# A change to a kernel

A Trainium2 kernel in Tile. Each change is traced through the code before it is run; then its result is given, and at the end why.

## The inputs

The reference program's inputs, by name, type and shape:

~~~text
x: float32 [1, 256, 256, 128]
L0_conv_mask: float32 [1, 256, 256]
L0_conv_ln_w: float32 [128]
L0_conv_ln_b: float32 [128]
L0_conv_w_tri: float32 [128, 4]
L0_conv_w_q: float32 [128, 128]
L0_conv_w_k: float32 [128, 128]
L0_conv_w_v: float32 [128, 128]
L0_conv_w_g: float32 [128, 128]
L0_conv_b_g: float32 [128]
L0_conv_w_o: float32 [128, 128]
L0_conv_b_o: float32 [128]
L1_conv_Wa1: float32 [128, 16]
L1_conv_ba1: float32 [16]
L1_conv_Wa2: float32 [128, 16]
L1_conv_ba2: float32 [16]
L1_conv_Wb1: float32 [128, 16]
L1_conv_bb1: float32 [16]
L1_conv_Wb2: float32 [128, 16]
L1_conv_bb2: float32 [16]
L1_conv_ln2_g: float32 [16]
L1_conv_ln2_b: float32 [16]
L1_conv_Wg: float32 [128, 128]
L1_conv_bg: float32 [128]
L1_conv_Wz: float32 [16, 128]
L1_conv_bz: float32 [128]
L2_conv_ln_in_w: float32 [128]
L2_conv_ln_in_b: float32 [128]
L2_conv_Wga: float32 [128, 128]
L2_conv_bga: float32 [128]
L2_conv_Wla: float32 [128, 128]
L2_conv_bla: float32 [128]
L2_conv_Wgb: float32 [128, 128]
L2_conv_bgb: float32 [128]
L2_conv_Wlb: float32 [128, 128]
L2_conv_blb: float32 [128]
L2_conv_ln_o_w: float32 [128]
L2_conv_ln_o_b: float32 [128]
L2_conv_Wgo: float32 [128, 128]
L2_conv_bgo: float32 [128]
L2_conv_Wlo: float32 [128, 128]
L2_conv_blo: float32 [128]
L3_conv_w1: float32 [1, 9, 128, 1]
L3_conv_b1: float32 [1]
L3_conv_w2: float32 [1, 9, 128, 128]
L3_conv_b2: float32 [128]
~~~

## The kernel

This version passes the check below. Parts that the changes do not touch are left out, as marked.

~~~python
from contextlib import ExitStack
from functools import partial
import concourse.bass as bass
import concourse.tile as tile
from concourse import library_config, mybir
from concourse.masks import make_identity
from concourse._compat import with_exitstack
F32 = mybir.dt.float32
AF = mybir.ActivationFunctionType
ALU = mybir.AluOpType
AX = mybir.AxisListType
DRAM = bass.MemoryType.DRAM
PSUM = bass.MemoryType.PSUM
P = 128
N = 256
D = 128
T = N * N
SC = 2048
NSC = T // SC
CK = 512
# ... lines 21 to 25 left out
TAPS = 9
@with_exitstack
def kernel_body(ctx: ExitStack, tc: tile.TileContext, a: dict, out: bass.AP):
    nc = tc.nc
    x_tok = a["x"].rearrange("b i j d -> (b i j) d")
    out_tok = out.rearrange("b i j d -> (b i j) d")
    dram = ctx.enter_context(tc.tile_pool(name="dram", bufs=1, space=DRAM))
# ... lines 33 to 49 left out
    NP = N + 8
# ... lines 51 to 54 left out
    tD = dram.tile([1, (N + 2) * NP], F32, name="tD")
# ... lines 56 to 121 left out
    W2 = ("ga", "la", "gb", "lb", "go", "lo")
# ... lines 123 to 144 left out
    kcol = const.tile([P, 3], F32, name="kcol")
# ... lines 146 to 149 left out
    def gn_part(stats, lo, hi, name):
        mv = const.tile([P, 2], F32, name=name)
        nc.vector.bn_aggr(mv, stats[:, lo:hi, :].rearrange("p n s -> p (n s)"))
# ... lines 153 to 162 left out
    def gn_groups(mv, name):
        with tc.tile_pool(name=name + "_ps", bufs=1, space=PSUM, reuse_waits="tile") as ps, tc.tile_pool(name=name + "_sb", bufs=1, reuse_waits="tile") as sb:
            pm = ps.tile([P, 1], F32, name=name + "_pm")
            nc.tensor.matmul(pm, lhsT=gmat, rhs=mv[:, 0:1], start=True, stop=True)
            mean = const.tile([P, 1], F32, name=name + "_mean")
            nc.vector.tensor_copy(mean, pm)
# ... lines 169 to 195 left out
    with tc.tile_pool(name="x0", bufs=1, reuse_waits="tile") as xres, tc.tile_pool(name="p0", bufs=3, reuse_waits="tile") as sb:
        held = {s: xres.tile([P, SC], F32, name=f"x0_{s}") for s in range(RES, NSC)}
        with tc.tile_pool(name="p0ps", bufs=3, space=PSUM, reuse_waits="tile") as ps, tc.tile_pool(name="f0ps", bufs=2, space=PSUM, reuse_waits="tile") as fps, tc.tile_pool(name="f0", bufs=1, reuse_waits="tile") as wk, tc.manual_schedule():
# ... lines 199 to 205 left out
            def folds():
# ... lines 207 to 235 left out
                pb = fps.tile([P, 1], F32, name="f1_z", tag="f0")
                nc.tensor.matmul(pb, lhsT=wz0, rhs=ln2b, start=True, stop=True)
                nc.vector.tensor_scalar(wz4, wz4, g4, None, ALU.mult)
                yield
                nc.vector.tensor_add(bz, pb, bz0)
# ... lines 241 to 254 left out
                for lo, hi in ((0, 4), (4, 6)):
                    pc = fps.tile([P, (hi - lo) * D], F32, name="f0_pc2", tag="f0")
                    nc.tensor.matmul(
                        pc, lhsT=cen, rhs=w2[:, lo:hi, :].rearrange("p w d -> p (w d)"), start=True, stop=True
                    )
                    yield
                    nc.vector.tensor_copy(w2[:, lo:hi, :].rearrange("p w d -> p (w d)"), pc)
# ... lines 262 to 267 left out
                nc.vector.tensor_scalar(kcol[:, 0:1], b2, -1.0, None, ALU.mult)
                nc.vector.scalar_tensor_tensor(kcol[:, 1:2], pk, -1.0, b2, ALU.mult, ALU.subtract)
                nc.vector.scalar_tensor_tensor(kcol[:, 2:3], b2, 2.0, pk, ALU.mult, ALU.add)
# ... lines 271 to 275 left out
            for s in range(NSC):
                xt = xts.pop(s)
                xc = held[s] if s in held else sb.tile([P, SC], F32, name="p0_xc", tag="xs")
# ... lines 279 to 305 left out
        def fetch():
            if to_load:
                s = to_load.pop(0)
                loaded[s] = sb.tile([P, SC], F32, name="p1_xc", tag="xs")
                nc.sync.dma_start(loaded[s], xT[:, s * SC : (s + 1) * SC])
        def keep():
            if to_store:
                s = to_store.pop(0)
# ... lines 314 to 344 left out
        with tc.tile_pool(name="p1", bufs=2, reuse_waits="tile") as wk_sb, tc.tile_pool(name="p1ps", bufs=4, space=PSUM, reuse_waits="tile") as ps, tc.tile_pool(name="p1pe", bufs=1, space=PSUM, reuse_waits="tile") as psE:
# ... lines 346 to 351 left out
            with tc.manual_schedule():
# ... lines 353 to 355 left out
                for i, s in enumerate(order):
# ... lines 357 to 365 left out
                    sums.append((s, sq))
# ... lines 367 to 375 left out
                    for c in range(4):
                        store = partial(store_pair, s, c, tr)
                        if c == 3 or i == NSC - 2 and c == 2 or i == NSC - 1 and c > 0:
                            late.append(store)
                        else:
                            store(nc.gpsimd)
                    while len(sums) > (i < NSC - 1):
                        j, sq = sums.pop(0)
# ... lines 384 to 403 left out
    with tc.tile_pool(name="p2e", bufs=6, reuse_waits="tile") as eb, tc.tile_pool(name="p2c", bufs=1, reuse_waits="tile") as cs:
        triT = cs.tile([P, NH, 2, N], F32, name="triT")
        with tc.tile_pool(name="p2", bufs=2, reuse_waits="tile") as sb, tc.tile_pool(name="p2S", bufs=2, space=PSUM, reuse_waits="tile") as psS, tc.tile_pool(name="p2z", bufs=1, space=PSUM, reuse_waits="tile") as psZ, tc.tile_pool(name="p2M", bufs=3, space=PSUM, reuse_waits="tile") as psM, ExitStack() as by_hand:
# ... lines 407 to 434 left out
            def project(g, what, c):
                t = groups[g]
                cs_ = slice(c * CK, (c + 1) * CK)
                pm = psM.tile([P, CK], F32, name="p2_mm")
                if what == "v":
                    for k in range(4):
                        b = c * 4 + k
                        nc.tensor.matmul(
                            pm[:, k * D : (k + 1) * D], lhsT=t["xn"][:, b * P : (b + 1) * P], rhs=wf[:, 2 * D : 3 * D],
                            start=True, stop=True,
                        )
                    nc.vector.tensor_tensor(
                        t["v"][:, c * 4 : c * 4 + 4, :], pm.rearrange("p (k d) -> p k d", d=D), cv, ALU.add
# ... lines 448 to 450 left out
                nc.tensor.matmul(pm, lhsT=w, rhs=t["xn"][:, cs_], start=True, stop=True)
                if what == "q":
                    nc.scalar.activation(t["q"][:, cs_], pm, AF.Identity, bias=cq, scale=qscale)
                elif what == "k":
                    nc.scalar.activation(t["k"][:, cs_], pm, AF.Identity, bias=cqkg[:, 1:2])
                else:
                    nc.scalar.activation(t["g"][:, cs_], pm, AF.Tanh, bias=bgh, scale=0.5)
# ... lines 458 to 484 left out
            def attend(i0):
                g, r0_ = divmod(i0, G)
                t = groups[g]
                t["o"] = psM.tile([P, 2, N], F32, name="p2_o", tag="p2_mm")
# ... lines 489 to 499 left out
                for r in (r0_, r0_ + 1):
                    _, es = rows.pop(g * G + r)
# ... lines 502 to 538 left out
            def output(g, c):
                t = groups[g]
                x1 = t["x"][:, c * CK : (c + 1) * CK]
                pd = psM.tile([P, CK], F32, name="p2_mm")
# ... lines 543 to 581 left out
            def turn_pair(h):
                pt = psM.tile([P, 2, N], F32, name="p2i_t", tag="p2_mm")
# ... lines 584 to 603 left out
            for j in range(2 * NG + 5):
# ... lines 605 to 611 left out
                if j == 20:
# ... lines 613 to 626 left out
                    nc.sync.dma_start(
                        tD[:, NP : 2 * NP].rearrange("o (a w) -> o a w", w=8),
# ... lines 629 to 672 left out
    slots = [x1_scope.enter_context(tc.tile_pool(name=f"x1_{i}", bufs=1, reuse_waits="tile")) for i in range(SLOTS)]
    xs = {}
    def load1(s, slot):
        xs[s] = slots[slot].tile([P, SC], F32, name="x1", tag="x1")
        nc.sync.dma_start(xs[s], x1T[:, s * SC : (s + 1) * SC])
# ... lines 678 to 681 left out
    with tc.tile_pool(name="chk", bufs=1, reuse_waits="tile") as sb, tc.tile_pool(name="chkps", bufs=1, space=PSUM, reuse_waits="tile") as ps:
# ... lines 683 to 690 left out
    with tc.If(again > 0):
# ... lines 692 to 697 left out
        for s in order1[:FIRST]:
            nc.sync.dma_start(xs[s], x1T[:, s * SC : (s + 1) * SC])
# ... lines 700 to 706 left out
    with tc.tile_pool(name="f1ps", bufs=1, space=PSUM, reuse_waits="tile") as ps:
        for w, wf_, ub, vb, n in ((u1, v1, ub1, vb1, "1"), (u2, v2, ub2, vb2, "2")):
            nc.vector.tensor_scalar(wf_, w, r1, None, ALU.mult)
            pb = ps.tile([P, 1], F32, name="f1_u" + n)
            for q in range(4):
                nc.tensor.matmul(pb[32 * q : 32 * q + 32, :], lhsT=wf_, rhs=m1, start=True, stop=True)
            nc.vector.tensor_tensor(vb, ub, pb, ALU.subtract)
        nc.vector.tensor_scalar(wgf, wg1, r1, None, ALU.mult)
        pb = ps.tile([P, 1], F32, name="f1_g")
        nc.tensor.matmul(pb, lhsT=wgf, rhs=m1, start=True, stop=True)
        nc.vector.tensor_tensor(bgf, bg1, pb, ALU.subtract)
# ... lines 718 to 721 left out
    with x1_scope:
        with tc.tile_pool(name="p3", bufs=3, reuse_waits="tile") as sb, tc.tile_pool(name="p3ps", bufs=3, space=PSUM, reuse_waits="tile") as ps, tc.manual_schedule():
            halves, done = [], []
            def close3():
                s, s1 = halves.pop(0)
                ab = sb.tile([P, CK], F32, name="p3_ab", bufs=12)
                nc.scalar.activation(ab, s1, AF.Sigmoid)
                done.append((s, ab))
            def store3():
                s, ab = done.pop(0)
# ... lines 732 to 734 left out
            for i, s in enumerate(order1):
                p1 = ps.tile([P, CK], F32, name="p3_1")
                p2 = ps.tile([P, CK], F32, name="p3_2")
                for pp, w in ((p1, v1), (p2, v2)):
                    for c in range(4):
                        nc.tensor.matmul(
                            pp[32 * c : 32 * c + 32, :], lhsT=w, rhs=xs[s][:, c * CK : (c + 1) * CK],
# ... lines 742 to 750 left out
                halves.append((s, s1))
# ... lines 752 to 757 left out
        with tc.tile_pool(name="z", bufs=2, reuse_waits="tile") as sb, tc.tile_pool(name="zps", bufs=3, space=PSUM, reuse_waits="tile") as ps, tc.manual_schedule():
# ... lines 759 to 782 left out
            at = turn_z(0)
            for k in range(16):
                nxt = turn_z(k + 1)
                pz = tri_multiply(nc, ps, at, AB[k // 2][1], k % 2).rearrange("p t n -> p (t n)")
                at = nxt
# ... lines 788 to 813 left out
        with tc.tile_pool(name="p4", bufs=3, reuse_waits="tile") as sb, tc.tile_pool(name="p4psg", bufs=2, space=PSUM, reuse_waits="tile") as psg, tc.tile_pool(name="p4psz", bufs=2, space=PSUM, reuse_waits="tile") as psz, tc.manual_schedule():
# ... lines 815 to 826 left out
            def gate4(i):
                if i < NSC:
                    xt = xs[order[i]]
# ... lines 830 to 842 left out
            def sum4():
                i = sums.pop(0)
                nc.scalar.activation(
                    junk, xs[order[i]], AF.Square, bias=c1neg, accum_out=qsum[:, i : i + 1]
# ... lines 847 to 852 left out
            for i, s in enumerate(order):
                xt = xs[s]
# ... lines 855 to 866 left out
                gt = gts.pop(i)
# ... lines 868 to 882 left out
                sums.append(i)
                if len(sums) > 1:
                    sum4()
                if i:
                    s_ = order[i - 1]
                    nc.sync.dma_start(x2T[:, s_ * SC : (s_ + 1) * SC], xs[s_])
# ... lines 889 to 895 left out
    x_pool = x_scope.enter_context(tc.tile_pool(name="x57", bufs=7, reuse_waits="tile"))
# ... lines 897 to 905 left out
    wf2 = const.tile([P, 5, D], F32, name="wf2")
    nc.vector.tensor_scalar(wf2, w2[:, 0:5, :], r2, None, ALU.mult)
# ... lines 908 to 914 left out
    with tc.tile_pool(name="f2", bufs=1, reuse_waits="tile") as sb, tc.tile_pool(name="f2ps", bufs=1, space=PSUM, reuse_waits="tile") as ps:
# ... lines 916 to 919 left out
        nc.tensor.matmul(pg, lhsT=wf2[:, 4, :], rhs=m2neg, start=True, stop=True)
        gcol = const.tile([P, 1], F32, name="gcol")
        nc.vector.tensor_copy(gcol, pg)
    H2 = 2 * CK
# ... lines 924 to 936 left out
    with tc.tile_pool(name="p5", bufs=2, reuse_waits="tile") as sb, tc.tile_pool(name="p5q", bufs=4, reuse_waits="tile") as sq_pool, tc.tile_pool(name="p5psX", bufs=1, space=PSUM, reuse_waits="tile") as psX, tc.tile_pool(name="p5psM", bufs=3, space=PSUM, reuse_waits="tile") as psM, tc.manual_schedule():
        xs, sqs, zns, vars_ = {}, {}, {}, {}
        def load5(s):
            if s < NSC:
                xs[s] = x_pool.tile([P, SC], F32, name="p5_x", tag="x")
                (nc.gpsimd if s < KB else nc.sync).dma_start(xs[s], x2T[:, s * SC : (s + 1) * SC])
        def square5(s):
            if s < NSC:
                sqs[s] = sq_pool.tile([P, SC], F32, name="p5_sq")
                nc.scalar.activation(sqs[s], xs[s], AF.Square, bias=mr2neg, scale=r2)
        def store_block(dram_row, lo, hi, t):
            by_c = dram_row.rearrange("o (s c t) -> c (o s) t", c=4, t=CK)
            for c in range(4):
                nc.sync.dma_start(by_c[c, lo:hi, :], t[32 * c + lo : 32 * c + hi, :])
        def sums5(lo, hi):
            st = psX.tile([P, 2, CK], F32, name="p5_st")
            for s in range(lo, hi):
                for i, (w, src) in enumerate(((slide2, xs[s]), (slide, sqs[s]))):
                    for c in range(4):
                        nc.tensor.matmul(
                            st[32 * c : 32 * c + 32, i, :], lhsT=w[:, 31 - s : 63 - s],
                            rhs=src[:, c * CK : (c + 1) * CK], start=(s == lo), stop=(s == hi - 1),
# ... lines 959 to 961 left out
            nc.scalar.activation(mean2, st[:, 0, :], AF.Square, bias=off2)
            var = sb.tile([P, CK], F32, name="p5_var")
            nc.vector.tensor_tensor(var, st[:, 1, :], mean2, ALU.subtract)
# ... lines 965 to 974 left out
        def factor5(b):
            v = vars_.pop(b)
# ... lines 977 to 984 left out
        def normalise5(s):
            if s < NSC:
                nc.vector.scalar_tensor_tensor(zns[s], xs[s], m2, zns[s], ALU.subtract, ALU.mult)
                del xs[s]
        def product5(s, i, h):
            pm = psM.tile([P, 2, CK], F32, name="p5_pm")
            for c in range(2):
                k = 2 * h + c
                nc.tensor.matmul(
                    pm[:, c, :], lhsT=wf2[:, i, :], rhs=zns[s][:, k * CK : (k + 1) * CK], start=True, stop=True
                )
            return pm.rearrange("p c t -> p (c t)")
# ... lines 997 to 1006 left out
        for h, rb in enumerate(broadcast_rows(psM, var, 0, "p5_pm", tag="p5_pm")):
            hs = slice(h * H2, (h + 1) * H2)
            nc.vector.scalar_tensor_tensor(zns[0][:, hs], xs[0][:, hs], m2, rb, ALU.subtract, ALU.mult)
        del xs[0]
# ... lines 1011 to 1015 left out
        for s in range(NSC):
# ... lines 1017 to 1021 left out
            for h in range(2):
                hs = slice(h * H2, (h + 1) * H2)
# ... lines 1024 to 1048 left out
        for s in gates:
            for h in range(2):
                nc.scalar.activation(
                    gates[s][:, h * H2 : (h + 1) * H2], product5(s, 4, h), AF.Sigmoid, bias=b2w[:, 4:5]
# ... lines 1053 to 1063 left out
    def row7(s):
        at = 32 * (s % 4)
        return rs2[at : at + 1, :]
# ... lines 1067 to 1076 left out
    with tc.tile_pool(name="p6", bufs=3, reuse_waits="tile") as sb, tc.tile_pool(name="p6ps", bufs=3, space=PSUM, reuse_waits="tile") as ps:
        nc.vector.memset(k1, 0.0)
        nc.gpsimd.memset(k2, 0.0)
        with tc.manual_schedule():
# ... lines 1081 to 1094 left out
            at = turn6(0)
            for c in range(D):
# ... lines 1097 to 1100 left out
                pz = tri_multiply(nc, ps, at, quads[q][1], c % 4).rearrange("p t n -> p (t n)")
                at = nxt
# ... lines 1103 to 1113 left out
    R = 8
    NR = N // R
    H = R // 2
    BW = NP // 8
    x3r = x3T.rearrange("d (h w) -> d h w", w=N)
    xs9 = {}
    def load9(s, own=None, queue=nc.sync):
        if s < NR:
            if s % 9 not in (6, 7):
                xs9[s] = x_pool.tile([P, R, N], F32, name="p9_x", tag="x")
            else:
                xs9[s] = own.tile([P, R, N], F32, name="p9_x")
            queue.dma_start(xs9[s], x3r[:, s * R : (s + 1) * R, :])
    g1 = const.tile([P, NSC + 1], F32, name="g1")
    g2 = const.tile([P, NSC + 1], F32, name="g2")
    with tc.tile_pool(name="p7", bufs=2, reuse_waits="tile") as sb, tc.tile_pool(name="p7psX", bufs=2, space=PSUM, reuse_waits="tile") as psX, tc.tile_pool(name="p7psM", bufs=2, space=PSUM, reuse_waits="tile") as psM, tc.manual_schedule():
# ... lines 1130 to 1139 left out
        def normalise_k(s, h):
            if s < NSC:
                hs = slice(h * H2, (h + 1) * H2)
# ... lines 1143 to 1147 left out
        def product7(src, w, h):
            pm = psM.tile([P, 2, CK], F32, name="p7_pm")
            for c in range(2):
                k = 2 * h + c
                nc.tensor.matmul(pm[:, c, :], lhsT=w, rhs=src[:, k * CK : (k + 1) * CK], start=True, stop=True)
            return pm.rearrange("p c t -> p (c t)")
        def gate7(s, h):
            if s < NSC and s not in gates:
                hs = slice(h * H2, (h + 1) * H2)
                if h == 0:
                    gts[s] = sb.tile([P, SC], F32, name="p7_g", bufs=5)
                pg = product7(xs7[s], wf2[:, 4, :], h)
                zg = gts[s][:, hs]
                nc.vector.scalar_tensor_tensor(zg, pg, gcol, rbs[s][:, hs], ALU.add, ALU.mult)
                nc.scalar.activation(zg, zg, AF.Sigmoid, bias=b2w[:, 4:5])
        def sums7(x, junk, i):
            nc.scalar.activation(junk, x, AF.Identity, bias=m2neg, accum_out=g1[:, i : i + 1])
            nc.scalar.activation(junk, x, AF.Square, bias=m2neg, accum_out=g2[:, i : i + 1])
        def finish7(s):
            x = xs7.pop(s)
            if s < NSC - 2:
                sums7(x, junk, s)
            else:
                for h in range(2):
                    hs = slice(h * H2, (h + 1) * H2)
                    sums7(x[:, hs], junk[:, hs], s + h)
            del gts[s]
            nc.sync.dma_start(x3T[:, s * SC : (s + 1) * SC], x)
        st7 = sb.tile([P, 4, 6], F32, name="p7_st", bufs=1)
        mv7 = sb.tile([P, 4], F32, name="p7_mv", bufs=1)
        def stats7():
            nc.vector.bn_aggr(mv7[:, 0:2], st7.rearrange("p n s -> p (n s)"))
            nc.vector.tensor_tensor(mv7[:, 2:3], mv7[:, 0:1], m2, ALU.subtract)
            nc.vector.tensor_scalar(g1[:, NSC:], mv7[:, 2:3], float(SC), None, ALU.mult)
            nc.vector.scalar_tensor_tensor(mv7[:, 3:4], mv7[:, 2:3], mv7[:, 2:3], mv7[:, 1:2], ALU.mult, ALU.add)
            nc.vector.tensor_scalar(g2[:, NSC:], mv7[:, 3:4], float(SC), None, ALU.mult)
        load7k(0)
        load7x(3)
        spread_z(0)
        spread_z(1)
        nc.vector.scalar_tensor_tensor(k1, k1, -1.0 / D, k1, ALU.mult, ALU.mult)
        nc.vector.tensor_tensor(k2, k2, k1, ALU.add)
        nc.vector.tensor_scalar(k2, k2, 0.0, None, ALU.max)
        nc.scalar.activation(k2, k2, AF.Sqrt, bias=epst, scale=1.0 / D)
        nc.vector.reciprocal(k1, k2)
        nc.sync.dma_start(rkD.rearrange("o (p t) -> p (o t)", p=P), k1)
        for c in range(4):
            nc.sync.dma_start(rk[32 * c : 32 * c + 32, :], rkD.rearrange("o (s c t) -> c (o s) t", c=4, t=CK)[c])
        for s in range(1, 3):
            load7k(s)
        load7x(4)
        for s in range(3):
            gate7(s, 0)
            gate7(s, 1)
            if s < 2:
                spread_z(s + 2)
                load_row7(s + 4)
        spread_k(0)
        normalise_k(0, 0)
        normalise_k(0, 1)
        for s in range(NSC):
            load_row7(s + 6)
            load7k(s + 3)
            last = s == NSC - 1
            for h in range(2):
                hs = slice(h * H2, (h + 1) * H2)
                gate7(s + AHEAD, h)
                pl = product7(ks[s], w2[:, 5, :], h)
                nc.vector.scalar_tensor_tensor(
                    pl if last else gts[s][:, hs], pl, b2w[:, 5:6], gts[s][:, hs], ALU.add, ALU.mult
                )
                if h == 0:
                    spread_k(s + 1)
                    spread_z(s + AHEAD + 1)
                normalise_k(s + 1, h)
                if last:
                    nc.vector.tensor_tensor(xs7[s][:, hs], pl, xs7[s][:, hs], ALU.add)
                    if h == 0:
                        finish7(s - 1)
                    for c in range(2):
                        k = 2 * h + c
                        nc.vector.bn_stats(st7[:, k, :], xs7[s][:, k * CK : (k + 1) * CK])
                    nc.sync.dma_start(x3T[:, s * SC + h * H2 : s * SC + (h + 1) * H2], xs7[s][:, hs])
            del ks[s]
            if last:
                stats7()
            elif s == NSC - 2:
                for h in range(2):
                    hs = slice(h * H2, (h + 1) * H2)
                    nc.gpsimd.tensor_tensor(xs7[s][:, hs], xs7[s][:, hs], gts[s][:, hs], ALU.add)
            else:
                nc.gpsimd.tensor_tensor(xs7[s], xs7[s], gts[s], ALU.add)
# ... lines 1240 to 1245 stand in the diff
    nc.vector.tensor_reduce(d3[:, 0:1], g1, AX.X, ALU.add)
    nc.vector.tensor_reduce(d3[:, 1:2], g2, AX.X, ALU.add)
    nc.vector.tensor_scalar(d3, d3, 1.0 / T, None, ALU.mult)
    nc.vector.tensor_tensor(mv3[:, 0:1], d3[:, 0:1], m2, ALU.add)
    nc.vector.tensor_tensor(d3[:, 0:1], d3[:, 0:1], d3[:, 0:1], ALU.mult)
    nc.vector.tensor_tensor(mv3[:, 1:2], d3[:, 1:2], d3[:, 0:1], ALU.subtract)
    m3, r3 = gn_groups(mv3, "gn3")
    rs2_scope.close()
    w1f = const.tile([P, 32], F32, name="w1f")
    nc.vector.tensor_scalar(w1f, w1, r3, None, ALU.mult)
    s0 = const.tile([P, 1], F32, name="s0")
    k0 = const.tile([P, 1], F32, name="k0")
    with tc.tile_pool(name="f3ps", bufs=1, space=PSUM, reuse_waits="tile") as ps:
        pb = ps.tile([P, 1], F32, name="f3_s")
        for q in range(4):
            nc.tensor.matmul(pb[32 * q : 32 * q + 32, :], lhsT=w1f, rhs=m3, start=True, stop=True)
        nc.vector.tensor_scalar(s0, pb, -1.0, None, ALU.mult)
        nc.vector.scalar_tensor_tensor(k0, m3, -1.0, r3, ALU.mult, ALU.mult)
    BR = 16
    NB = N // BR
    LEAD = 6
    with tc.tile_pool(name="p9", bufs=2, reuse_waits="tile") as sb, tc.tile_pool(name="p9psM", bufs=2, space=PSUM, reuse_waits="tile") as psM, tc.tile_pool(name="p9psX", bufs=2, space=PSUM, reuse_waits="tile") as psX, tc.manual_schedule():
        xs, zs, pbs, qs, blocks = xs9, {}, {}, {}, {}
        er = sb.tile([P, SC], F32, name="p9_er", bufs=1)
        ebs, zps = {}, {}
        def tap_sums(x, n):
            pp = psX.tile([P, 2, CK], F32, name="p9_pp", tag="x")
            for c in range(n):
                nc.tensor.matmul(
                    pp[32 * c : 32 * c + 32, 0, :], lhsT=w1f, rhs=x[:, 2 * c : 2 * c + 2, :], start=True, stop=True
                )
            st = sb.tile([P, 2, N], F32, name="p9_st", bufs=3)
            nc.scalar.activation(
                st[0 : 32 * n].rearrange("p h w -> p (h w)"), pp[0 : 32 * n, 0, :], AF.Identity, bias=s0[0 : 32 * n]
            )
            return st
        def keep_taps(st, h0, n, queue=nc.sync):
            for c in range(n):
                at = 16 + (h0 + 2 * c + 1) * NP
                queue.dma_start(
                    sD_tap[:, at : at + 2 * NP].rearrange("k (h w) -> k h w", w=NP)[:, :, 0:N],
                    st[32 * c : 32 * c + TAPS],
                )
        def load_taps(St, row, up, width, at, lo=0, queue=nc.sync):
            n = P - lo
            src = sD_shift[:, 0:BW]
            first = 8 + (row - up + 1) * NP + (BW - width) // 2
            queue.dma_start(
                St[lo:P, :, at : at + width],
                bass.AP(
                    tensor=src.tensor, offset=src.offset + first, ap=[[BW, n], [SP_ + 1, TAPS], [1, width]]
                ),
            )
        def load_block(b, queue=nc.sync):
            St = sb.tile([P, TAPS, 2 * BW + 8], F32, name="p9_S")
            load_taps(St, b * BR, 1, BW + 8, BW, queue=queue)
            load_taps(St, b * BR, 0, BW, 0, queue=queue)
            blocks[b] = dict(St=St)
        def image_rows(d, row, n=BR):
            return d[:, row * NP : (row + n) * NP].rearrange("o (p w) -> p (o w)", w=BW)
        def sum_taps(b):
            k = blocks[b]
            St = k["St"].rearrange("p k w -> p w k")
            k["acc"] = sb.tile([P, BW + 8], F32, name="p9_acc", bufs=1)
            k["prod"] = sb.tile([P, BW, TAPS + 1], F32, name="p9_prod", bufs=1)
            nc.vector.tensor_reduce(k["acc"], St[:, BW:, :], AX.X, ALU.add)
            nc.vector.tensor_reduce(k["prod"][:, :, TAPS], St[:, 0:BW, :], AX.X, ALU.add)
        def relu_t(b):
            k = blocks[b]
            k["t"] = sb.tile([P, BW + 8], F32, name="p9_t")
            nc.scalar.activation(k["t"], k["acc"], AF.Relu, bias=b1)
        def shift_t(b):
            k = blocks[b]
            nc.gpsimd.tensor_tensor(k["t"], k["t"], inside, ALU.mult)
            t = k["t"][:, 0:BW]
            nine = bass.AP(tensor=t.tensor, offset=t.offset, ap=[list(t.ap[0]), [1, BW], [1, TAPS]])
            nc.gpsimd.tensor_tensor(
                k["prod"][:, :, 0:TAPS], nine, wsum.unsqueeze(1).to_broadcast([P, BW, TAPS]), ALU.mult
            )
        def keep_t(b, queue=nc.sync):
            queue.dma_start(image_rows(tD, b * BR + 1), blocks[b]["t"][:, 4 : 4 + BW])
        def load_t(b):
            t2 = blocks[b]["t2"] = sb.tile([P, BW], F32, name="p9_t2")
            nc.sync.dma_start(t2, image_rows(tD, b * BR))
        def image_u(b):
            k = blocks[b]
            k["u"] = sb.tile([P, BW], F32, name="p9_u")
            nc.vector.tensor_reduce(k["u"], k["prod"], AX.X, ALU.add)
        def relu_u(b):
            k = blocks[b]
            nc.scalar.activation(k["u"], k["u"], AF.Relu, bias=b1)
        def image_e(b):
            k = blocks[b]
            k["e"] = sb.tile([P, BW], F32, name="p9_e")
            nc.gpsimd.tensor_tensor(k["e"], k["u"], k["t2"], ALU.add)
        def keep_e(b, queue=nc.sync):
            k = blocks.pop(b)
            e = k["e"]
            if b < NB - 1:
                queue.dma_start(image_rows(eD, b * BR), e)
            else:
                queue.dma_start(image_rows(eD, N - BR, BR - 2), e[0 : P - 16, :])
                queue.dma_start(image_rows(eD, N - 2, 1), e[P - 8 : P, :])
                queue.dma_start(image_rows(eD, N - 1, 1), k["t"][P - 8 : P, 4 : 4 + BW])
        def row_e(s):
            at = 32 * (s % 4)
            return er[at : at + 1, :]
        def load_e(b):
            for s in range(2 * b, 2 * b + 2):
                nc.sync.dma_start(
                    row_e(s).rearrange("o (h w) -> o h w", w=N),
                    eD.rearrange("o (h w) -> o h w", w=NP)[:, s * R : (s + 1) * R, 4 : 4 + N],
                )
        def spread_e(s):
            if s < NR:
                ebs[s] = sb.tile([P, SC], F32, name="p9_eb", bufs=1)
                nc.gpsimd.partition_broadcast(ebs[s], row_e(s))
        def start_z(s):
            zps[s] = [psX.tile([P, H, N], F32, name="p9_zp", tag="x") for _ in range(2)]
            def take(lo, hi, src):
                h = lo // H
                nc.scalar.activation(zps[s][h][:, lo - h * H : hi - h * H, :], src, AF.Identity, bias=k0, scale=r3)
            take(0, 1, xs[s - 1][:, R - 1 : R, :] if s else xe[:, 1:2, :])
            take(1, H, xs[s][:, 0 : H - 1, :])
            if s + 1 < NR:
                take(H, R, xs[s][:, H - 1 : R - 1, :])
            else:
                take(H, R - 2, xs[s][:, H - 1 : R - 3, :])
                take(R - 2, R, xs[s][:, R - 2 : R, :])
        def finish_z(s):
            zs[s] = sb.tile([P, R, N], F32, name="p9_z", bufs=3)
            zf, eb = zs[s].rearrange("p h w -> p (h w)"), ebs.pop(s)
            for h, zp in enumerate(zps.pop(s)):
                hs = slice(h * H2, (h + 1) * H2)
                nc.vector.tensor_tensor(zf[:, hs], zp.rearrange("p h w -> p (h w)"), eb[:, hs], ALU.add)
        def product9(src, h):
            pm = psM.tile([P, H, N], F32, name="p9_pm")
            for c in range(2):
                r = h * H + 2 * c
                nc.tensor.matmul(
                    pm[:, 2 * c : 2 * c + 2, :], lhsT=w2c, rhs=src[:, r : r + 2, :], start=True, stop=True
                )
            return pm
        def p_half(s, h):
            rows_ = slice(h * H, (h + 1) * H)
            pm = product9(zs[s], h)
# ... lines 1392 to 1399 stand in the diff
        def q_half(s, h):
            rows_ = slice(h * H, (h + 1) * H)
            q = qs[s]
            pm = product9(pbs[s], h)
            nc.vector.scalar_tensor_tensor(
                q[:, rows_, 0 : N - 2], pm[:, :, 0 : N - 2], kcol[:, 1:2], q[:, rows_, 0 : N - 2], ALU.max, ALU.add
            )
            nc.vector.scalar_tensor_tensor(
                q[:, rows_, N - 2 : N - 1], pm[:, :, N - 1 : N], kcol[:, 1:2], q[:, rows_, N - 2 : N - 1],
                ALU.max, ALU.add,
            )
        def emit(s):
            qf = qs.pop(s).rearrange("p h w -> p (h w)")
            ot = sb.tile([P, SC // P, D], F32, name="p9_o")
            for h in range(2):
                pt = psX.tile([P, 2 * H, D], F32, name="p9_pt", tag="x")
                for k in range(2 * H):
# ... lines 1417 to 1423 stand in the diff
                s, ot = outs.pop(0)
                nc.sync.dma_start(out_tok[s * SC : (s + 1) * SC, :].rearrange("(k p) d -> p k d", p=P), ot)
        xe = xs7[NSC - 1].rearrange("p (h w) -> p h w", w=N)[:, R - 2 : R, :]
        S0 = sb.tile([P, TAPS, 2 * BW + 8], F32, name="p9_S")
        nc.gpsimd.memset(S0, 0.0)
        load9(6, sb, nc.gpsimd)
        def taps(s, queue=nc.sync):
# ... lines 1431 to 1456 stand in the diff
        load_block(1, nc.scalar)
        image_e(0)
        keep_e(0)
        load_e(0)
        start_z(0)
        sum_taps(1)
        relu_t(1)
        shift_t(1)
        spread_e(0)
        load9(7, sb, nc.gpsimd)
        keep_t(1)
        for i in range(2):
            keep_taps(st[i], (4 + i) * R, 4)
        load_t(1)
        finish_z(0)
        spread_e(1)
        image_u(1)
        relu_u(1)
        image_e(1)
        load_block(2)
        keep_e(1)
        load_e(1)
        for s in range(NR + 2):
            b = s // 2 + 2
            if s > 1 and s % 2 == 0 and b <= NB:
                load_e(b - 1)
            keep_out()
            load9(s + 8, sb)
            if s % 2 == 1 and b < NB:
                load_t(b)
            if s < NR:
                pbs[s] = sb.tile([P, R, N], F32, name="p9_pb")
                nc.scalar.activation(pbs[s][:, :, 0:1], zs[s][:, :, 0:1], AF.Identity, bias=kcol[:, 0:1])
                if s + 1 < NR:
                    start_z(s + 1)
# ... lines 1492 to 1499 stand in the diff
            if 0 < s <= NR:
# ... lines 1501 to 1507 stand in the diff
                sum_taps(b) if s % 2 == 0 else image_u(b)
            if s + LEAD < NR:
                taps(s + LEAD)
            if s % 2 == 1 and b + 1 < NB:
                load_block(b + 1)
            if s > 1:
                emit(s - 2)
            if b < NB:
                if s % 2 == 0:
                    relu_t(b)
                    shift_t(b)
                    keep_t(b, nc.gpsimd)
                else:
# ... lines 1521 to 1527 stand in the diff
    x_scope.close()
def general_attention(tc, d, w, dram, stats1):
    nc = tc.nc
    G = 4
    GT = G * N
    qscale = 1.0 / float(HC) ** 0.5
    statD = dram.tile([N // G, P, 12], F32, name="statD")
    with tc.tile_pool(name="gac", bufs=1, reuse_waits="tile") as cs, tc.tile_pool(name="ga", bufs=1, reuse_waits="tile") as sb, tc.tile_pool(name="gae", bufs=2, reuse_waits="tile") as eb, tc.tile_pool(name="gaS", bufs=2, space=PSUM, reuse_waits="tile") as psS, tc.tile_pool(name="gaT", bufs=2, space=PSUM, reuse_waits="tile") as psT, tc.tile_pool(name="gaM", bufs=2, space=PSUM, reuse_waits="tile") as psM:
        tri = cs.tile([P, NH, 2, N], F32, name="ga_tri")
        nc.sync.dma_start(
            tri.rearrange("p h t n -> p (h t) n"),
            d["triD"][:NH, :].rearrange("h (t p n) -> p (h t) n", p=P, n=N),
        )
        rs = cs.tile([P, 2, N], F32, name="ga_rs0")
        nc.sync.dma_start(rs, d["rsD"].rearrange("o (t p n) -> p (o t) n", p=P, n=N))
        for h in range(NH):
            nc.vector.scalar_tensor_tensor(
                tri[:, h, :, :], tri[:, h, :, :], w["toff"][:, h : h + 1], rs, ALU.add, ALU.mult
            )
            nc.vector.tensor_scalar(tri[:, h, :, :], tri[:, h, :, :], w["ctri"][:, h : h + 1], None, ALU.add)
        bg = cs.tile([P, 1], F32, name="ga_bg")
        nc.vector.tensor_add(bg, w["b_g"], w["cqkg"][:, 2:3])
        with tc.For_i(0, N // G) as g:
            gs = bass.ds(g * GT, GT)
            xn = sb.tile([P, GT], F32, name="ga_xn")
            xr = sb.tile([P, GT], F32, name="ga_xr")
            nc.sync.dma_start(xr, d["xT"][:, gs])
            rb = sb.tile([P, GT], F32, name="ga_rb")
            nc.sync.dma_start(rb, d["rsD"][:, gs].to_broadcast([P, GT]))
            nc.vector.scalar_tensor_tensor(xn, xr, w["mneg"], rb, ALU.add, ALU.mult)
            mb = sb.tile([P, G, N], F32, name="ga_mb")
            nc.sync.dma_start(mb, d["mbD"][bass.ds(g * G, G), :].unsqueeze(0).to_broadcast([P, G, N]))
            qT = sb.tile([P, GT], F32, name="ga_q")
            kT = sb.tile([P, GT], F32, name="ga_k")
            gT = sb.tile([P, GT], F32, name="ga_g")
            v = sb.tile([P, GT // P, D], F32, name="ga_v")
            for c in range(GT // CK):
                cs_ = slice(c * CK, (c + 1) * CK)
                for m, dst in ((0, qT), (1, kT), (3, gT)):
                    pm = psM.tile([P, CK], F32, name="ga_mm")
                    nc.tensor.matmul(
                        pm, lhsT=w["wf"][:, m * D : (m + 1) * D], rhs=xn[:, cs_], start=True, stop=True
                    )
                    if m == 0:
                        nc.vector.tensor_scalar(dst[:, cs_], pm, w["cqkg"][:, 0:1], qscale, ALU.add, ALU.mult)
                    elif m == 1:
                        nc.vector.tensor_scalar(dst[:, cs_], pm, w["cqkg"][:, 1:2], None, ALU.add)
                    else:
                        nc.scalar.activation(dst[:, cs_], pm, AF.Sigmoid, bias=bg)
                pm = psM.tile([P, CK], F32, name="ga_mm")
                for k in range(4):
                    b = c * 4 + k
                    nc.tensor.matmul(
                        pm[:, k * D : (k + 1) * D], lhsT=xn[:, b * P : (b + 1) * P], rhs=w["wf"][:, 2 * D : 3 * D],
                        start=True, stop=True,
                    )
                nc.vector.tensor_tensor(
                    v[:, c * 4 : c * 4 + 4, :], pm.rearrange("p (k d) -> p k d", d=D), w["cv"], ALU.add
                )
            x1 = sb.tile([P, GT], F32, name="ga_x1")
            go = sb.tile([P, GT], F32, name="ga_go")
            st = sb.tile([P, 2, 6], F32, name="ga_st")
            for r in range(G):
                o = psM.tile([P, N], F32, name="ga_o", tag="ga_mm")
                for h in range(NH):
                    hp = slice(h * HC, (h + 1) * HC)
                    S = psS.tile([P, 2, N], F32, name="ga_S")
                    for t in range(2):
                        nc.tensor.matmul(
                            S[:, t, :], lhsT=qT[hp, r * N + t * P : r * N + (t + 1) * P],
                            rhs=kT[hp, r * N : (r + 1) * N], start=True, stop=True,
                        )
                    e = eb.tile([P, 2, N], F32, name="ga_e")
                    nc.vector.tensor_tensor(e, S, tri[:, h, :, :], ALU.add)
                    nc.vector.tensor_tensor(e, e, mb[:, r, :].unsqueeze(1).to_broadcast([P, 2, N]), ALU.add)
                    nmax = eb.tile([P, 2], F32, name="ga_nmax")
                    nc.vector.tensor_reduce(nmax, e, AX.X, ALU.max, negate=True)
                    sums = eb.tile([P, 2], F32, name="ga_sum")
                    for t in range(2):
                        nc.scalar.activation(
# ... lines 1608 to 1626 left out
            for c in range(2):
                cs_ = slice(c * CK, (c + 1) * CK)
                pd = psM.tile([P, CK], F32, name="ga_mm")
                nc.tensor.matmul(pd, lhsT=w["wo"], rhs=go[:, cs_], start=True, stop=True)
                nc.vector.scalar_tensor_tensor(x1[:, cs_], pd, w["b_o"], xr[:, cs_], ALU.add, ALU.add)
                nc.vector.bn_stats(st[:, c, :], x1[:, cs_])
            nc.sync.dma_start(d["x1T"][:, gs], x1)
            nc.sync.dma_start(
                statD[bass.ds(g, 1), :, :].rearrange("g p s -> p (g s)"), st.rearrange("p c s -> p (c s)")
# ... lines 1636 to 1639 left out
def tri_turn(nc, ps, sb, A, c, ident, evacuate):
# ... lines 1641 to 1645 left out
    at = sb.tile([P, 2, N], F32, name="tp_at")
    evacuate(at, pa)
    return at
def tri_multiply(nc, ps, at, B, c):
    Bc = B[:, c, :].rearrange("p (u n) -> p u n", u=2)
    pz = ps.tile([P, 2, N], F32, name="tp_z")
    for t in range(2):
        for u in range(2):
            nc.tensor.matmul(
                pz[:, t, :], lhsT=at[:, u, t * P : (t + 1) * P], rhs=Bc[:, u, :], start=(u == 0), stop=(u == 1)
# ... lines 1656 to 1667 left out
def kernel(**inputs):
# ... lines 1669 to 1681 left out
    outs = []
    for i, (shape, dtype) in enumerate(_OUTS):
        dt = _mybir.dt.from_np(_np.dtype(dtype))
        outs.append(nc.dram_tensor(f"out_{i}_dram", shape, dt, kind="ExternalOutput").ap())
    with _tile.TileContext(nc) as tc:
        kernel_body(tc, args, outs[0])
    r = _run(nc, [arrays], core_ids=[0])
    return r.results[0]["out_0_dram"]
~~~

## The check

Each version is built for the chip and then run in the instruction-level simulator with its race detector on. The run must end, and the outputs must be finite and agree with the reference within bounds. A version can fail by a data race, a semaphore race, a deadlock, NaN or inf, wrong values, a read of memory that it has not written, or a refusal by the build. The simulator fills memory that was never written with NaN and refuses most reads of bytes that still belong to an earlier tile. Tile gives a tile its slot at its first write; tiles of one tag take their slots in the order in which the code first writes them, while other ready work may be reordered; a deadlock over slots is found when the kernel is built.

## Change 1, to the kernel above

~~~diff
--- before.py
+++ after.py
@@ -1240,6 +1240,12 @@
             if s and not last:
                 finish7(s - 1)
             load7x(s + 5) if s + 5 < NSC else load9(s + 5 - NSC)
+        pm = psM.tile([P, 2, CK], F32, name="p7_pm")
+        for c in range(7):
+            nc.tensor.matmul(
+                pm[:, c % 2, :], lhsT=wf2[:, 4, :], rhs=wf2[:, 0:4, :].rearrange("p w d -> p (w d)"),
+                start=True, stop=True,
+            )
     load9(5, queue=nc.gpsimd)
     mv3 = const.tile([P, 2], F32, name="mv3")
     d3 = const.tile([P, 2], F32, name="d3")
@@ -1392,8 +1398,8 @@
             nc.vector.scalar_tensor_tensor(
                 pbs[s][:, rows_, 1:N], pm[:, :, 0 : N - 1], kcol[:, 0:1], zs[s][:, rows_, 1:N], ALU.max, ALU.add
             )
-        def residual(s):
-            q, pb = qs[s], pbs[s]
+        def residual(s, lo=0, hi=R):
+            q, pb = qs[s][:, lo:hi], pbs[s][:, lo:hi]
             nc.gpsimd.tensor_tensor(q[:, :, 1 : N - 2], q[:, :, 1 : N - 2], pb[:, :, 0 : N - 3], ALU.add)
             nc.gpsimd.tensor_tensor(q[:, :, N - 2 : N], q[:, :, N - 2 : N], pb[:, :, N - 2 : N], ALU.add)
             nc.gpsimd.tensor_tensor(q[:, :, 0:1], q[:, :, 0:1], pb[:, :, N - 1 : N], ALU.add)
@@ -1417,7 +1423,13 @@
                     b = h * 2 * H + k
                     nc.tensor.transpose(pt[:, k, :], qf[:, b * P : (b + 1) * P], ident)
                 nc.scalar.copy(ot[:, h * 2 * H : (h + 1) * 2 * H, :], pt)
-            outs.append((s, ot))
+                if s == NR - 1:
+                    at = s * SC + h * H2
+                    nc.sync.dma_start(
+                        out_tok[at : at + H2, :].rearrange("(k p) d -> p k d", p=P), ot[:, h * 2 * H : (h + 1) * 2 * H, :]
+                    )
+            if s < NR - 1:
+                outs.append((s, ot))
         outs = []
         def keep_out():
             if outs:
@@ -1431,26 +1443,26 @@
             keep_taps(tap_sums(xs[s], 4), s * R, 4, queue)
         keep_taps(tap_sums(xe, 1), N - 2, 1)
         taps(0)
-        taps(1)
-        st = tap_sums(xs[2], 4)
-        load_taps(S0, N - 1, 1, BW, BW + 4, P - 8)
+        st = tap_sums(xs[1], 4)
+        load_taps(S0, N - 1, 1, BW, BW + 4, P - 8, nc.scalar)
+        keep_taps(st, R, 4, nc.scalar)
         blocks[-1] = dict(St=S0)
         load_block(0)
+        st = tap_sums(xs[2], 4)
         sum_taps(-1)
         relu_t(-1)
-        keep_taps(st, 2 * R, 4, nc.scalar)
         shift_t(-1)
-        nc.sync.dma_start(image_rows(tD, 0, 1), blocks.pop(-1)["t"][P - 8 : P, 4 : 4 + BW])
         sum_taps(0)
         relu_t(0)
-        taps(3, nc.scalar)
+        keep_taps(st, 2 * R, 4, nc.scalar)
         shift_t(0)
         keep_t(0)
         load_t(0)
+        nc.sync.dma_start(image_rows(tD, 0, 1), blocks.pop(-1)["t"][P - 8 : P, 4 : 4 + BW])
         image_u(0)
-        st = [tap_sums(xs[4], 4)]
         relu_u(0)
-        st.append(tap_sums(xs[5], 4))
+        taps(3, nc.scalar)
+        st = [tap_sums(xs[i], 4) for i in (4, 5)]
         pm = psM.tile([P, H, N], F32, name="p9_pm")
         for c in range(6):
             nc.tensor.matmul(pm[:, 0:2, :], lhsT=w2c, rhs=xs[0][:, 0:2, :], start=True, stop=True)
@@ -1492,8 +1504,10 @@
                 qs[s] = sb.tile([P, R, N], F32, name="p9_q", bufs=3)
                 nc.scalar.activation(qs[s], xs[s], AF.Identity, bias=kcol[:, 2:3])
             if s < NR:
-                p_half(s, 0)
-                p_half(s, 1)
+                for h in range(2):
+                    p_half(s, h)
+                    if s == NR - 1:
+                        residual(s, h * H, h * H + H)
                 del xs[s]
             if s + 1 < NR:
                 finish_z(s + 1)
@@ -1501,7 +1515,10 @@
                 q_half(s - 1, 0)
                 q_half(s - 1, 1)
                 del pbs[s - 1], zs[s - 1]
-            if s < NR:
+            if s == NR:
+                last = qs[s - 1][:, :, N - 1 : N]
+                nc.vector.tensor_scalar(last, last, kcol[:, 1:2], None, ALU.add)
+            if s < NR - 1:
                 residual(s)
                 spread_e(s + 2)
             if b < NB:
@@ -1521,7 +1538,7 @@
                     relu_u(b)
                     image_e(b)
                     keep_e(b, nc.gpsimd)
-            if 0 < s <= NR:
+            if 0 < s < NR:
                 last = qs[s - 1][:, :, N - 1 : N]
                 nc.scalar.activation(last, last, AF.Identity, bias=kcol[:, 1:2])
         keep_out()
~~~

### Trace

1. Hunks in the diff's order.
 - After the p7 loop: a third use of tag `p7_pm` in `psM` (2 bufs), with seven matmuls from `wf2` into `pm[:, c % 2, :]`.
 - `residual`: gains a row range `lo:hi` on `qs[s]` and `pbs[s]`.
 - `emit`: for `s == NR - 1`, two half stores of `ot` replace the `outs.append`.
 - p9 prologue: slab 1's taps go by `tap_sums` and `keep_taps(..., nc.scalar)`. The `S0` load moves to the scalar queue, the `xs[2]` taps and `taps(3)` move later, and the store of block -1's row into `tD` moves below `load_t(0)`.
 - Main loop: for s = 31, `residual` runs per half, and the last column's `kcol` add moves to VectorE at s = 32 before `emit`.

2. Added p7 matmuls. `wf2` is `[P, 5, D]`. `lhsT=wf2[:, 4, :]` is 128x128, and `wf2[:, 0:4, :]` flattens to 512 contiguous fp32 columns. The output `pm[:, c % 2, :]` is 512 fp32, one 2 KiB bank. The Trainium skill's PSUM page sets the limit of one output per bank, and this meets it exactly. `wf2` is written by `nc.vector.tensor_scalar(wf2, w2[:, 0:5, :], r2, None, ALU.mult)`. Nothing reads `pm`, each matmul has `start=True`, and MATMULs complete in program order. The tile takes the slot of an earlier `p7_pm`, whose VectorE reader Tile orders before it. Here no wrong value can come from this result, which is never read.

3. `residual` by halves. For s = 31, h = 0 takes rows 0:4 and h = 1 rows 4:8. Each half needs `pbs[31][:, rows_, :]`. Column 0 is written by the `activation(pbs[s][:, :, 0:1], ...)`, and columns 1..255 by `p_half(s, h)` for that half. `qs[31]` is written whole by the Identity activation just above. In each half, columns 1..253, 254..255 and 0 are updated once. `if s < NR - 1: residual(s)` excludes 31, so no second addition occurs. `spread_e(s + 2)` is also skipped at 31, where 33 fails `if s < NR` anyway. GpSimd touches only SBUF.

4. The last column. Before, s = 1..32 added `kcol[:, 1:2]` to `qs[s - 1]`. Now s = 1..31 do so on ScalarE, and s = 32 does it for `qs[31]` through `tensor_scalar(..., ALU.add)`. `q_half(31, ...)` writes columns 0..254 and this line writes column 255, so they are disjoint. At s = 32 the add stands ahead of `emit(30)`, and `emit(31)` comes at s = 33. Each slab gets one add before its transposes.

5. `emit(31)`. H = 4, so each half copies 8 blocks of 128. `at = 31 * 2048 + h * 1024`, and the end for h = 1 is 65536 = T. The view is `[128, 8, 128]` on both sides. The copy to that half of `ot` precedes the DMA, and the missing `outs` entry prevents a duplicate store.

6. Tap rows in `sD`. N = 256, NP = 264, BW = 33, and `keep_taps` puts row r at 16 + (r + 1)·264. The `S0` load starts at 8 + 255·264 for eight partitions of 33, with tap shifts 0..8, so its last element is 15 + 256·264. That stays inside row 254, which `keep_taps(tap_sums(xe, 1), N - 2, 1)` wrote. The padding is set in left-out lines. Does `load_block(0)` still find slab 1? Its upper read ends at 15 + 17·264, the end of row 15. `taps(0)` supplies rows 0..7, and `keep_taps(st, R, 4, nc.scalar)` supplies rows 8..15 and is written before `load_block(0)`. Tile sees the stores ahead of the load in program order.

7. `st` rebinding. The `xs[1]` value is stored before `st = tap_sums(xs[2], 4)`. The `xs[2]` value is stored by `keep_taps(st, 2 * R, 4, nc.scalar)`, and rows 16..23 are first wanted by `load_block(1)`, which comes later. `taps(3, nc.scalar)`, rows 24..31, also precedes `load_block(1, nc.scalar)`. `p9_st` has 3 bufs; the live tiles at the end are slab 3's, 4's and 5's.

8. The moved `tD` store. Who writes row 0 of `tD` before it is read? `image_rows(d, row, n=BR)` is `d[:, row * NP : (row + n) * NP]`.
 - `keep_t(0)` uses `image_rows(tD, 0 * 16 + 1)`, elements 264..4487, image rows 1..16.
 - `load_t(0)` uses `image_rows(tD, 0)`, elements 0..4223, image rows 0..15.
 - Row 0, elements 0..263, is supplied by `image_rows(tD, 0, 1), blocks.pop(-1)["t"][P - 8 : P, 4 : 4 + BW]`.

 In the old order that store stood right after `shift_t(-1)`, ahead of `load_t(0)`. The new order is `keep_t(0)`, `load_t(0)`, then the store. Tile derives dependencies from program order, so the pair becomes a write after a read: the store waits for the load, and the load does not wait for the store. Both are issued on the sync queue with the load first. No schedule that honours the recorded dependency gives the load the new row.

9. Does anything else fill row 0? The one other printed write is `tD[:, NP : 2 * NP]`, elements 264..527, which is row 1. Lines 613 to 626 and 629 to 672 are left out; whether they touch row 0 is not shown. On the printed lines, elements 0..263 hold the NaN fill when `load_t(0)` runs.

10. Effect. Row 0 is 264 elements, 33 per partition, so partitions 0..7 of `t2` are unfilled data. `image_e(0)` adds `k["t2"]` to `u`, so those partitions of `e` would take that data. `keep_e(0)` writes them to `eD` row 0. `load_e(0)` reads columns 4..259 for s = 0, `spread_e(0)` broadcasts them, and `finish_z(0)` adds them into `zs[0]`. That feeds `product9` and the output. If a hidden line had put finite data there, the first image row would simply be wrong.

11. Slots after the move. `p9_t` has 2 bufs. Block -1's `t` and block 0's `t` are both live until the store, and block 1's `t` comes after it. No slot cycle arises.

12. Weighing. The other hunks hold up. The deciding fault is `load_t(0)` reading `tD` row 0 ahead of its only printed writer, certain on every schedule. Since memory not yet written holds NaN, the forecast is that NaN appears in `t2` and `e`. A report phrased as an unwritten read is the near alternative, and finite wrong values come next, if hidden lines left data in that row.

Verdict before the run: it produces NaN or inf (chance of passing: 4 in 100).

### Result

The version produced NaN or inf.

~~~text
NonfiniteError: tD_73 has 264 nan elements, 6.25%
~~~

## Trying a fix

Steps 8 to 10 of the trace found this. `load_t(0)` reads 16 rows of 264, 4224 elements of `tD`; the 264 NaN elements are row 0, and 264 / 4224 is the reported 6.25%. The `image_rows(tD, 0, 1)` store must precede that load.

~~~diff
--- before.py
+++ after.py
@@ -1458,6 +1458,6 @@
         shift_t(0)
         keep_t(0)
+        nc.sync.dma_start(image_rows(tD, 0, 1), blocks.pop(-1)["t"][P - 8 : P, 4 : 4 + BW])
         load_t(0)
-        nc.sync.dma_start(image_rows(tD, 0, 1), blocks.pop(-1)["t"][P - 8 : P, 4 : 4 + BW])
         image_u(0)
         relu_u(0)
~~~

With the store written first, Tile makes `load_t(0)` wait for it, so all 16 rows are present; rows 1 to 15 still come from `keep_t(0)`. The two `p9_t` slots hold blocks -1 and 0, and block 1 is written after the store, so no slot cycle is added. Rows read by `load_block(0)`, `load_block(1)` and `load_block(2)` end at 15, 31 and 47, all stored earlier. A second fault hidden by the NaN, such as one in the last slab's halves, is the remaining risk and looks small. Chance of passing: 93 in 100.

The patched version passed the check.

The run confirms that issuing the `image_rows(tD, 0, 1)` store ahead of `load_t(0)` clears the failure; the patched version was not run on a chip. The patch cures the fault: the load now depends on its producer. It gives up only the store's place behind the load and keeps it behind `keep_t(0)`. Right after `shift_t(-1)` would serve too.

## Why change 1 failed

The rule is that a read must follow its producer in program order. It comes from the code and from the way Tile takes dependencies: a store written after a load waits for the load, and nothing makes the load wait for it. Before the change the store stood right after `shift_t(-1)`, ahead of the load.

A chip would be harmed too: `t2` takes whatever DRAM held, `image_e(0)` adds it, and it reaches the output through `eD` and `finish_z(0)`. That case was not run.

The trace in hindsight. Step 8 decided it, and its recount holds. Step 6 is too wide in "That stays inside row 254": by its own layout the stored columns of row 254 run from 16 + 255 · 264 to 7 + 256 · 264, while the `S0` load runs from 8 + 255 · 264 to 15 + 256 · 264, so it also reads 8 padding elements on each side, which rest on the left-out lines.

Step 1's "a third use of tag `p7_pm`" holds if callers are counted: the one earlier printed site is in `product7`, which `gate7` and the slab loop both call. Step 9 is false in "The one other printed write": `keep_t(1)` also writes `tD`, from 17 · 264 = 4488, and the main loop's `keep_t(b, nc.gpsimd)` writes later rows; row 0 is still untouched.

Step 9 left open lines 613 to 626 and 629 to 672. The failing result settles that: none of them had filled row 0. The spread through `e` and `zs[0]` in step 10 was not shown by a run. No second fault appeared, and the patched version passed with the other hunks in place.

To carry over. When a prologue's DRAM stores and loads are reordered, compute the element range of each load that moved relative to a store, and check that the writer whose value each element needs stands earlier in program order, since an older writer would leave only stale data; Tile will not make a load wait for a store written after it.
